# Rescheduling of the attention phase: key and value hand-off, value buffers, first maxima, and the spread of the first weight job over steps

A Trainium2 kernel in raw Bass, reviewed for correctness before it was run.

## The reference

~~~python
import numpy as np
import jax
import jax.numpy as jnp
def _softmax(x, axis=-1):
    return jax.nn.softmax(x, axis=axis)
def _gelu(x):
    return jax.nn.gelu(x, approximate=True)
def _silu(x):
    return jax.nn.silu(x)
def _sigmoid(x):
    return jax.nn.sigmoid(x)
def _layernorm(x, axis=-1, eps=1e-05):
    m = jnp.mean(x, axis=axis, keepdims=True)
    v = jnp.var(x, axis=axis, keepdims=True)
    return (x - m) / jnp.sqrt(v + eps)
def _scatter_add(tgt, idx, src, axis=0):
    return tgt.at[idx].add(src)
def _segment_sum(src, seg, n):
    return jax.ops.segment_sum(src, seg, n)
kernel_name = 'mk_xattn_ffn_d1_seqx_r4_d72389'
def setup_inputs(seed: int=0):
    np.random.seed(seed)
    _w = jnp.asarray
    def _rec_inputs():
        import jax
        import jax.numpy as jnp
        _rk = jax.random.key(seed)
        x = -0.0003929 + 0.9999 * jax.random.normal(jax.random.fold_in(_rk, 1), (16, 128, 1024), jnp.float32)
        _lenS = 128 - jax.random.randint(jax.random.fold_in(_rk, 7), (16,), 0, max(1, 128 // 4) + 1, jnp.int32)
        _lenS2 = 128 - jax.random.randint(jax.random.fold_in(_rk, 8), (16,), 0, max(1, 128 // 4) + 1, jnp.int32)
        _ctx_1024P = jax.random.normal(jax.random.fold_in(_rk, 11), (16, 16, 256), jnp.float32)
        _ctx_1024c = jax.random.dirichlet(jax.random.fold_in(_rk, 511), 0.3 * jnp.ones((16,), jnp.float32), (16, 128))
        _ctx_1024t = jnp.einsum('bsk,bkd->bsd', _ctx_1024c, _ctx_1024P)
        _ctx_1024t = _ctx_1024t * jax.lax.rsqrt(jnp.mean(jnp.square(_ctx_1024t)) + 1e-12) * 0.953939
        ctx_1024 = -1.39393e-06 + 0.999914 * (_ctx_1024t + 0.3 * jax.random.normal(jax.random.fold_in(_rk, 611), (16, 128, 256), jnp.float32))
        return (x, ctx_1024)
    x, ctx_1024 = _rec_inputs()
    def _L0_xattn_setup():
        import jax, jax.numpy as jnp
        import numpy as np
        import math
        DIM_V = 128
        key = jax.random.key(seed)
        k1, k2, k3, k4, k5, k6 = jax.random.split(key, 6)
        B, C, N, M = (8, DIM_V, 1024, 256)
        pcd_up = jax.random.normal(k1, (B, C, N), dtype=jnp.float32)
        pcd_down = jax.random.normal(k2, (B, C, M), dtype=jnp.float32)
        s = 1.0 / math.sqrt(C)
        Wq = jax.random.normal(k3, (C, C), dtype=jnp.float32) * s
        Wk = jax.random.normal(k4, (C, C), dtype=jnp.float32) * s
        Wv = jax.random.normal(k5, (C, C), dtype=jnp.float32) * s
        Wskip = jax.random.normal(k6, (C, C), dtype=jnp.float32) * s
        return {'pcd_up': pcd_up, 'pcd_down': pcd_down, 'Wq': Wq, 'Wk': Wk, 'Wv': Wv, 'Wskip': Wskip}
    _L0_xattn_all = _L0_xattn_setup()
    _L0_xattn_in = {k: v for k, v in _L0_xattn_all.items() if k in ('Wq', 'Wk', 'Wv', 'Wskip')}
    del _L0_xattn_all
    def _L0_ffn_setup():
        import jax, jax.numpy as jnp
        import numpy as np
        GROUP = 64
        def dequantize(W_q, scale, zero):
            out, half = W_q.shape
            hi = W_q >> 4 & 15
            lo = W_q & 15
            w = jnp.stack([hi, lo], axis=-1).reshape(out, half * 2).astype(scale.dtype)
            w = w.reshape(out, -1, GROUP)
            w = (w - zero[:, :, None]) * scale[:, :, None]
            return w.reshape(out, half * 2)
        key = jax.random.key(seed)
        ks = jax.random.split(key, 10)
        hidden, inter = (1024, 2752)
        B, S = (4, 256)
        x = jax.random.normal(ks[0], (B, S, hidden), dtype=jnp.float32)
        gate_Wq = jax.random.randint(ks[1], (inter, hidden // 2), 0, 64, dtype=jnp.int32)
        up_Wq = jax.random.randint(ks[2], (inter, hidden // 2), 0, 64, dtype=jnp.int32)
        down_Wq = jax.random.randint(ks[3], (hidden, inter // 2), 0, 64, dtype=jnp.int32)
        gate_scale = jax.random.uniform(ks[4], (inter, hidden // GROUP)) * 0.01 + 0.0001
        gate_zero = jax.random.uniform(ks[5], (inter, hidden // GROUP)) * 15.0
        up_scale = jax.random.uniform(ks[6], (inter, hidden // GROUP)) * 0.01 + 0.0001
        up_zero = jax.random.uniform(ks[7], (inter, hidden // GROUP)) * 15.0
        down_scale = jax.random.uniform(ks[8], (hidden, inter // GROUP)) * 0.01 + 0.0001
        down_zero = jax.random.uniform(ks[9], (hidden, inter // GROUP)) * 15.0
        return {'x': x, 'gate_Wq': gate_Wq, 'up_Wq': up_Wq, 'down_Wq': down_Wq, 'gate_scale': gate_scale, 'gate_zero': gate_zero, 'up_scale': up_scale, 'up_zero': up_zero, 'down_scale': down_scale, 'down_zero': down_zero}
    _L0_ffn_all = _L0_ffn_setup()
    _L0_ffn_in = {k: v for k, v in _L0_ffn_all.items() if k in ('gate_Wq', 'up_Wq', 'down_Wq', 'gate_scale', 'gate_zero', 'up_scale', 'up_zero', 'down_scale', 'down_zero')}
    del _L0_ffn_all
    return {'x': x, 'ctx_1024': ctx_1024, 'L0_xattn_Wq': _L0_xattn_in['Wq'], 'L0_xattn_Wk': _L0_xattn_in['Wk'], 'L0_xattn_Wv': _L0_xattn_in['Wv'], 'L0_xattn_Wskip': _L0_xattn_in['Wskip'], 'L0_ffn_gate_Wq': _L0_ffn_in['gate_Wq'], 'L0_ffn_up_Wq': _L0_ffn_in['up_Wq'], 'L0_ffn_down_Wq': _L0_ffn_in['down_Wq'], 'L0_ffn_gate_scale': _L0_ffn_in['gate_scale'], 'L0_ffn_gate_zero': _L0_ffn_in['gate_zero'], 'L0_ffn_up_scale': _L0_ffn_in['up_scale'], 'L0_ffn_up_zero': _L0_ffn_in['up_zero'], 'L0_ffn_down_scale': _L0_ffn_in['down_scale'], 'L0_ffn_down_zero': _L0_ffn_in['down_zero']}
def reference(x, ctx_1024, L0_xattn_Wq, L0_xattn_Wk, L0_xattn_Wv, L0_xattn_Wskip, L0_ffn_gate_Wq, L0_ffn_up_Wq, L0_ffn_down_Wq, L0_ffn_gate_scale, L0_ffn_gate_zero, L0_ffn_up_scale, L0_ffn_up_zero, L0_ffn_down_scale, L0_ffn_down_zero):
    import jax
    import jax.numpy as jnp
    def _L0_xattn_ref(pcd_up, pcd_down, Wq, Wk, Wv, Wskip):
        import jax, jax.numpy as jnp
        import numpy as np
        import math
        DIM_V = 128
        q = jnp.einsum('oc,bcn->bon', Wq, pcd_up)
        k = jnp.einsum('oc,bcm->bom', Wk, pcd_down)
        v = jnp.einsum('oc,bcm->bom', Wv, pcd_down)
        C = q.shape[1]
        scale = jnp.sqrt(jnp.asarray(C, dtype=q.dtype))
        energy = jnp.einsum('bcn,bcm->bnm', q, k) / scale
        attention = jax.nn.softmax(energy, axis=-1)
        x = jnp.einsum('bnm,bcm->bcn', attention, v)
        skip = jnp.einsum('oc,bcn->bon', Wskip, pcd_up)
        return skip + x
    def _L0_ffn_ref(x, gate_Wq, up_Wq, down_Wq, gate_scale, gate_zero, up_scale, up_zero, down_scale, down_zero):
        import jax, jax.numpy as jnp
        import numpy as np
        GROUP = 64
        def dequantize(W_q, scale, zero):
            out, half = W_q.shape
            hi = W_q >> 4 & 15
            lo = W_q & 15
            w = jnp.stack([hi, lo], axis=-1).reshape(out, half * 2).astype(scale.dtype)
            w = w.reshape(out, -1, GROUP)
            w = (w - zero[:, :, None]) * scale[:, :, None]
            return w.reshape(out, half * 2)
        Wg = dequantize(gate_Wq, gate_scale, gate_zero)
        Wu = dequantize(up_Wq, up_scale, up_zero)
        Wd = dequantize(down_Wq, down_scale, down_zero)
        g = jnp.einsum('bsh,ih->bsi', x, Wg)
        u = jnp.einsum('bsh,ih->bsi', x, Wu)
        h = jax.nn.silu(g) * u
        return jnp.einsum('bsi,hi->bsh', h, Wd)
    x = x + _L0_xattn_ref(_layernorm(x, axis=-1), ctx_1024, L0_xattn_Wq, L0_xattn_Wk, L0_xattn_Wv, L0_xattn_Wskip)
    x = x + _L0_ffn_ref(_layernorm(x, axis=-1), L0_ffn_gate_Wq, L0_ffn_up_Wq, L0_ffn_down_Wq, L0_ffn_gate_scale, L0_ffn_gate_zero, L0_ffn_up_scale, L0_ffn_up_zero, L0_ffn_down_scale, L0_ffn_down_zero)
    return x
_drawn_inputs = setup_inputs
def setup_inputs(seed=0):
    import zlib
    import numpy as np
    out = dict(_drawn_inputs(seed))
    spreads = {}
    factors = {}
    for name, (base, spread) in spreads.items():
        noise = np.random.default_rng([zlib.crc32(name.encode()), seed]).standard_normal(out[name].shape)
        drawn = base * np.exp(spread * noise) if base else spread * noise
        out[name] = jnp.asarray(drawn.astype(out[name].dtype))
    for name, factor in factors.items():
        out[name] = (out[name] * factor).astype(out[name].dtype)
    return out
~~~

## The kernel before

This version passed the check below.

Parts that the change does not touch are left out, as marked.

~~~python
from contextlib import ExitStack
import numpy as np
import concourse.bass as bass
from concourse import mybir
F32 = mybir.dt.float32
F16 = mybir.dt.float16
BF16 = mybir.dt.bfloat16
I32 = mybir.dt.int32
ALU = mybir.AluOpType
ACT = mybir.ActivationFunctionType
X_AXIS = mybir.AxisListType.X
P = 128
B, C, N = 16, 128, 1024
M = 256
INTER = 2752
GROUP = 64
EPS = 1e-5
NT = N // P
NTH = NT // 2
H = N // 2
TOK = B * C
J = N // 256
PAIRS = INTER // 256
HALF = P // 2
WARM_UP = 10
JW = 1024
QG = P // (GROUP // 2)
NOUT = 512
# ... lines 29 to 31 left out
NOP = 7
A11, S3H, A12, S2H, S1H, A22, S4H = range(7)
B11, B21, B22, T1D, T3D, T4D, T2D = range(7)
GROUPS = 2
QUADS = 4
GT = TOK // GROUPS
XROWS = 5
STAGES = 4
# ... lines 40 to 45 left out
STEPS = B + 1
LAST = B // 2 - 1
XNS2 = 4
LATE = [(LAST - 1, X21), (LAST, X12), (LAST, X22), (LAST, X11), (LAST, X21)]
UNITS = [u for i in range(STEPS) for u in map(block_of_step, (i, i), ("between", "after")) if u] + LATE
NTH_UNIT = {u: n for n, u in enumerate(UNITS)}
NTH_SPLIT = {u: n for n, u in enumerate(u for u in UNITS if u[1] != X12)}
SUMS = [T3, T1, T2, T4]
# ... lines 54 to 67 left out
RING = [4, 5, 7]
USES = [("keys", 0)] + [use for i in range(STEPS) for use in uses_of_step(i)]
NTH_USE = {use: n for n, use in enumerate(USES)}
XNS = 3
LATER = 2
def build(nc, x, ctx_in, att_weights, packed, grids, scales, zeros, out):
    ctx = ExitStack()
    with ctx:
        def sb(name, shape, dt):
            return ctx.enter_context(nc.sbuf_tensor(name, shape, dt))
        def sem(name):
            return ctx.enter_context(nc.semaphore(name))
# ... lines 80 to 108 left out
        xn2 = park[:, 3072:7168].rearrange("p (s n) -> p s n", s=XNS2)
        x12 = more[:, :].rearrange("p (c r) -> p c r", c=8)
        last_columns = xt[:, :, :, :, :].rearrange("p u a j t -> p u (a j) t").bitcast(F32)[:, :, :, (GT - P) // 2:]
        def mixed(k, u):
            if k < LAST:
                return last_columns[:, u, :, :]
            return stage[:, 1:3, :].rearrange("p s (h c r) -> p (s h) c r", h=2, c=8)[:, u - T1, :, :]
        def xt_of(k, u, part):
            return xt[:, u, part, :, P * k:P * k + P]
        spare = w_gu1[:, :, :, :].rearrange("p a o n -> p (a o n)").bitcast(F32)
        ctx_sb = spare[:, 1024:1536].rearrange("p (s m) -> p s m", s=2)
        kk = spare[:, 1536:2048].rearrange("p (s m) -> p s m", s=2)
        v_t = spare[:, 2048:2560].rearrange("p (s h c) -> p s h c", s=2, h=2)
        w_att = spare[:, 2560:3072].rearrange("p (w c) -> p w c", w=4)
        qk_t = spare[:, 3072:3200]
        spare_acc = xt[:, T2:T4 + 1, :, :, :].rearrange("p u a j t -> p (u a j t)").bitcast(F32).rearrange(
            "p (s n) -> p s n", n=N)
        def acc(t):
            return spare_acc[:, t, :] if t < B - STAGES else stage[:, t % STAGES, :]
        def row(b):
            return stage[:, b % XROWS, :] if b % XROWS < STAGES else spare[:, 0:1024]
        pow2 = sb("pow2", [P, 16], F32)
        pow2_tmp = sb("pow2_tmp", [P, 8], F32)
        ident = sb("ident", [P, P], F32)
        stats = sb("stats", [P, 2, 2, 6], F32)
# ... lines 134 to 142 left out
        ps = ctx.enter_context(nc.psum_tensor("ps", [P, 8, 512], F32))
        ps_e = [ps[:, 2 * f:2 * f + 2, :].rearrange("p b (t m) -> p (b t) m", m=M) for f in range(2)]
        ps_o = ps[:, 6, :]
        ps_m = ps[:, 7, :]
        def ring_bank(use):
            return ps[:, RING[NTH_USE[use] % 3], :] if use in NTH_USE else ps_m
        s_weights_in = sem("s_weights_in")
# ... lines 150 to 157 left out
        s_add11 = [sem("s_add11_0"), sem("s_add11_1")]
        s_add12 = [[sem(f"s_add12_{g}_{n}") for n in range(QUADS)] for g in range(2)]
        s_add2 = [sem("s_add2_0"), sem("s_add2_1")]
        s_acc_in = [sem(f"s_acc_in{n}") for n in range(B)]
        s_out = sem("s_out")
        s_last = sem("s_last")
        s_const = sem("s_const")
        s_extreme = sem("s_extreme")
        s_extreme_all = sem("s_extreme_all")
        s_pow2 = sem("s_pow2")
        s_qk = sem("s_qk")
        s_qk_sb = sem("s_qk_sb")
        s_kv = sem("s_kv")
        s_kk_sb = sem("s_kk_sb")
        s_vt_sb = sem("s_vt_sb")
        s_stat = [sem("s_stat1"), sem("s_stat2")]
        s_mv = [sem("s_mv1"), sem("s_mv2")]
        s_eps = sem("s_eps")
        s_rstd = [sem("s_rstd1"), sem("s_rstd2")]
        s_xn = sem("s_xn")
        s_xn2 = sem("s_xn2")
        s_mixed = sem("s_mixed")
        s_first_energy = sem("s_first_energy")
        s_first_max = sem("s_first_max")
        s_energy = sem("s_energy")
# ... lines 183 to 250 left out
        block = ctx.enter_context(nc.Block())
        def wait(eng, s, count):
            if not isinstance(count, int) or count > 0:
                eng.wait_ge(s, count)
        @block.sync
        def _(sp):
            def load_batch(i):
                k, par = i // 2, i % 2
                if i >= 2:
                    if i > 2:
                        sp.wait_ge(s_x_in[par], 16 * k - 16 * (par == 0))
                    wait(sp, s_kv, i - 1)
                if i >= XROWS:
                    sp.wait_ge(s_xn2, i - XROWS + 1)
                    sp.wait_ge(s_store[i % XROWS], 16 * (i // XROWS))
                b = batch_of(i)
                if i == 0:
                    for h in range(2):
                        cols = slice(H * h, H * h + H)
                        sp.dma_start(row(0)[:, cols], x[b, :, cols]).then_inc(s_first_x_in[h], 16)
                sp.dma_start(ctx_sb[:, par, :], ctx_in[b, :, :]).then_inc(s_ctx_in[par], 16)
                if i:
                    sp.dma_start(row(i), x[b, :, :]).then_inc(s_x_in[par], 16)
            def store_batch(i):
                sp.wait_ge(s_res, 2 * i + 2)
                sp.dma_start(out[batch_of(i), :, :], row(i)).then_inc(s_store[i % XROWS], 16)
            def load_grid(job, done):
                wait(sp, s_weight, done)
                for g in range(QG):
                    rows = slice(g * P // QG, (g + 1) * P // QG)
# ... lines 281 to 329 left out
        def _(pool):
# ... lines 331 to 337 left out
            def inverse_deviation(which, b):
                count[0] += 1
                par = b % 2
                wait(pool, s_rstd[which], b)
                pool.wait_ge(s_mv[which], b + 1)
                pool.tensor_tensor(var_eps[:, which:which + 1], mv[:, which, par, 1:2], eps[:, :],
# ... lines 344 to 399 left out
            def fourth_block(group):
                pool.wait_ge(s_h1, 2 * group + 2)
                wait(pool, s_h_lo, 7 * (group - 1) + S1H + 1)
                pool.tensor_tensor(s1h, u1[:, 0, :], u1[:, 1, :], ALU.add).then_inc(s_h_sum1, 1)
            for n in range(XROWS):
# ... lines 405 to 410 left out
        def _(pe):
# ... lines 412 to 418 left out
                    pe.wait_ge(s_prob_t_sb, 4 * b + 2 * f + h + 1)
                elif kind == "keys":
                    pe.wait_ge(s_vt_sb, of[0] + 1)
                elif of[0][1] == X12:
                    pe.wait_ge(s_x12, of[0][0] + 1)
                else:
                    pe.wait_ge(s_xt_lo, NTH_SPLIT[of[0]] + 1)
            def keys_values(b):
                par = b % 2
                bank = ring_bank(("keys", b))
                pe.wait_ge(s_ctx_in[par], 16 * (b // 2) + 16)
                bank_free(("keys", b))
                pe.matmul(bank[:, 0:M], qk_t, ctx_sb[:, par, :], start=True, stop=True)
                for h in range(2):
                    mm = pe.matmul(bank[:, M + C * h:M + C * h + C], ctx_sb[:, par, P * h:P * h + P],
                                   w_att[:, 2, :], start=True, stop=True)
                mm.then_inc(s_kv, 1)
            def probs_transposed(b, f):
                pe.wait_ge(s_prob, 2 * b + f + 1)
                for h in range(2):
                    bank_free(("probs", b, f, h))
                    bank = ring_bank(("probs", b, f, h))
                    for t in range(NTH):
                        mm = pe.transpose(bank[:, P * t:P * t + P],
                                          prob[:, NTH * f + t, P * h:P * h + P], ident[:, :])
                    mm.then_inc(s_prob_t, 1)
            def energies(b, f):
                par = b % 2
                if f == 0:
                    pe.wait_ge(s_kk_sb, b + 1)
                    pe.wait_ge(s_xn, b + 1)
                wait(pe, s_exp, 2 * b + f - 1)
                for t in range(NTH):
                    cols = slice(P * (NTH * f + t), P * (NTH * f + t) + P)
                    mm = pe.matmul(ps_e[f][:, t, :], xn[b % XNS][:, cols], kk[:, par, :], start=True, stop=True)
                    if b == 0 and f == 0 and t == 1:
                        mm.then_inc(s_first_energy, 1)
                mm.then_inc(s_energy, 1)
            def block_transposed(unit):
                k, u = unit
# ... lines 459 to 467 left out
                for j in range(J):
                    odd = u in (X21, X22)
                    of = xn2[:, (2 * k + int(second)) % XNS2, 256 * j + odd:256 * j + 256:2]
                    mm = pe.transpose(bank[:, P * j:P * j + P], of, ident[:, :])
                mm.then_inc(s_xt_ps, 1)
            def values(b, f):
                par = b % 2
                wait(pe, s_res, 2 * b + f)
                pe.matmul(ps_o, w_att[:, 3, :], xn[b % XNS][:, H * f:H * f + H], start=True, stop=False)
                if f == 0:
                    pe.wait_ge(s_vt_sb, b + 1)
                for h in range(2):
                    pe.wait_ge(s_prob_t_sb, 4 * b + 2 * f + h + 1)
                    mm = pe.matmul(ps_o, v_t[:, par, h, :], prob_t[:, f, h, :], start=False, stop=(h == 1))
                mm.then_inc(s_att, 1)
            pe.wait_ge(s_const, 4)
            for _ in range(WARM_UP):
                pe.matmul(ps_o[:, 0:P], ident[:, :], ident[:, :], start=True, stop=True)
            pe.wait_ge(s_weights_in, 16)
            pe.matmul(ps_m[:, 0:C], w_att[:, 1, :], w_att[:, 0, :], start=True, stop=True).then_inc(s_qk, 1)
            pe.wait_ge(s_qk_sb, 1)
            pe.wait_ge(s_more_weights_in, 16)
            keys_values(0)
            for i in range(B):
                if i != 1:
                    energies(i, 0)
# ... lines 494 to 508 left out
                probs_transposed(i, 0)
            def product(e, g, w, xb, bank, fresh):
                cols = slice(512 * g, 512 * g + 512)
                n = 0
# ... lines 513 to 518 left out
            def instance(n, e, g, lo, after):
                a, b, c = (ps[:, k, :] for k in range(3))
                if g == 0:
                    pe.wait_ge(s_weight_lo, lo + 1)
                wait(pe, s_silu0, n)
                product(e, g, W11, X11, a, True).then_inc(s_p1, 1)
                after(0)
                if g == 0:
                    pe.wait_ge(s_weight_lo, lo + 3)
                wait(pe, s_c21, n)
                product(e, g, S2, T2, b, True).then_inc(s_p6, 1)
                after(1)
                pe.wait_ge(s_m1, n + 1)
                product(e, g, W12, X21, a, False).then_inc(s_c11, 1)
                after(2)
                pe.wait_ge(s_u1, n + 1)
                product(e, g, S3, T3, b, False).then_inc(s_p7, 1)
                after(3)
                if g == 0:
                    pe.wait_ge(s_weight_lo, lo + 4)
                wait(pe, s_c12, n)
                product(e, g, S1, T1, c, True).then_inc(s_p5, 1)
                after(4)
                pe.wait_ge(s_u2, n + 1)
                product(e, g, W22, T4, b, False).then_inc(s_p4, 1)
                after(5)
                pe.wait_ge(s_c22, n + 1)
                product(e, g, S4, X22, c, False).then_inc(s_p3, 1)
                after(6)
            def down_product(bank, h, w, k, fresh):
                rows = slice(P * k, P * k + P)
                pe.matmul(bank, h_hi[:, h, rows], w_d[:, 0, w, :], start=fresh, stop=False, skip_group_check=not fresh)
                pe.matmul(bank, h_hi[:, h, rows], w_d[:, 1, w, :], start=False, stop=False, skip_group_check=not fresh)
                return pe.matmul(bank, h_lo[:, h, rows], w_d[:, 0, w, :], start=False, stop=True,
                                 skip_group_check=not fresh)
            def down_gap(group, at, lo=None):
                def h_ready(k, block):
                    if k == 0:
# ... lines 557 to 560 left out
                def p1(k):
                    h_ready(k, A11)
                    w_ready(k, 1)
                    wait(pe, s_out21, 4 * group + k - 1)
                    down_product(ps[:, 3 + k % 2, :], A11, B11, k, True).then_inc(s_down1, 1)
                def p2(k):
                    h_ready(k, A12)
                    w_ready(k, 2)
                    wait(pe, s_out11, 4 * group + k)
                    down_product(ps[:, 7, :], A12, B21, k, True).then_inc(s_down2, 1)
                def p6(k):
                    h_ready(k, S2H)
                    w_ready(k, 4)
                    pe.wait_ge(s_r1, 4 * group + k + 1)
                    down_product(ps[:, 3 + k % 2, :], S2H, T2D, k, False).then_inc(s_down6, 1)
                def p5(k):
                    h_ready(k, S1H)
                    wait(pe, s_out12, 4 * group + k - 1)
                    down_product(ps[:, 5 + k % 2, :], S1H, T1D, k, True).then_inc(s_down5, 1)
                def p7(k):
                    pe.wait_ge(s_r6, 4 * group + k + 1)
                    down_product(ps[:, 3 + k % 2, :], S3H, T3D, k, False).then_inc(s_down7, 1)
                def p4(k):
                    h_ready(k, A22)
                    pe.wait_ge(s_r7, 4 * group + k + 1)
                    down_product(ps[:, 3 + k % 2, :], A22, T4D, k, False).then_inc(s_down4, 1)
                def p3(k):
                    h_ready(k, S4H)
# ... lines 589 to 655 left out
            def y_shared(g):
# ... lines 657 to 659 left out
                else:
                    pe.wait_ge(s_c12, n0 + 2)
                y_term(2 * g, W11, X11, True).then_inc(s_y_shared, 1)
            def y_second(g):
                if g == 0:
# ... lines 665 to 667 left out
                y_term(2 * g + 1, W11, T1, True)
                y_term(2 * g + 1, W12, X22, False).then_inc(s_y, 1)
            def y_first(g):
                pe.wait_ge(s_y_copy, g + 1)
                y_term(2 * g, W12, X21, False).then_inc(s_y, 1)
            def last_bank(t, oh):
                return (6, 4, 2, 0)[t % 4] + oh
# ... lines 675 to 694 left out
            def last_halves(t):
# ... lines 696 to 698 left out
                for oh in range(2):
                    o, half = slice(NOUT * oh, NOUT * oh + NOUT), slice(HALF * oh, HALF * oh + HALF)
                    pe.matmul(ps[:, last_bank(t, oh), :], hy_lo[half, rows], w_last[half, oh, 1, o],
                              start=False, stop=True, skip_group_check=True).then_inc(s_down, 1)
            y_shared(0)
            y_shared(1)
# ... lines 705 to 709 left out
            for t in range(0, B, 2):
                last_down(t)
                last_down(t + 1)
                last_halves(t)
                last_halves(t + 1)
        @block.scalar
        def _(act):
            act.dma_start(w_att[:, 0:2, :], att_weights[:, 0:2, :]).then_inc(s_weights_in, 16)
            act.dma_start(w_att[:, 2:4, :], att_weights[:, 2:4, :]).then_inc(s_more_weights_in, 16)
            act.wait_ge(s_qk, 1)
            act.copy(qk_t, ps_m[:, 0:C]).then_inc(s_qk_sb, 1)
            def keys_out(b):
                act.wait_ge(s_kv, b + 1)
                act.mul(kk[:, b % 2, :], ring_bank(("keys", b))[:, 0:M], float(C) ** -0.5).then_inc(s_kk_sb, 1)
            def values_out(b):
                wait(act, s_att, 2 * b - 2)
                act.copy(v_t[:, b % 2, :, :], ring_bank(("keys", b))[:, M:M + 2 * C].rearrange(
                    "p (h c) -> p h c", h=2)).then_inc(s_vt_sb, 1)
            def probs_out(b, f):
                for h in range(2):
                    act.wait_ge(s_prob_t, 4 * b + 2 * f + h + 1)
                    act.copy(prob_t[:, f, h, :], ring_bank(("probs", b, f, h))).then_inc(s_prob_t_sb, 1)
            def exponentials(b, f):
                if b or f:
                    act.wait_ge(s_max, 2 * b + f + 1)
                for t in range(NTH):
                    if b == 0 and f == 0 and t % 2 == 0:
                        act.wait_ge((s_first_max, s_max)[t // 2], 1)
                    ex = act.activation(prob[:, NTH * f + t, :], ps_e[f][:, t, :], ACT.Exp,
                                        bias=neg_max[:, f, t:t + 1], accum_out=total[:, f, t:t + 1])
                ex.then_inc(s_exp, 1)
            def block_hi(unit):
# ... lines 742 to 744 left out
                if u == X12:
                    wait(act, s_mixed, nth_sum(k - 1, T1) + 1)
                    act.copy(more[:, :], bank).then_inc(s_x12, 1)
                else:
                    act.copy(xt_of(k, u, 0), bank.rearrange("p (j r) -> p j r", j=J)).then_inc(s_xt_hi, 1)
            def sum_hi(k, u):
                act.wait_ge(s_mixed, nth_sum(k, u) + 1)
# ... lines 752 to 761 left out
            def step(i):
# ... lines 763 to 769 left out
                if i == 0:
                    keys_out(1)
                if i < B:
                    normalize_probs(i, 0)
                if i >= 1:
                    probs_out(i - 1, 1)
                if i < B:
                    exponentials(i, 1)
                if block_of_step(i, "after"):
                    block_hi(block_of_step(i, "after"))
                if 0 < i < B - 1:
                    keys_out(i + 1)
                if i % 2 == 0 and k >= 0:
                    sum_hi(k, T3)
                elif k >= 1:
                    sum_hi(k - 1, T2)
                if i + 1 < B:
                    values_out(i + 1)
                if i < B:
                    probs_out(i, 0)
                if i < B:
                    normalize_probs(i, 1)
            def w_hi(e, first, n):
                return w_gu[e][:, 0, first:first + n, :].rearrange("p o n -> p (o n)")
            q = quant[:, :].bitcast(F32)
            r = raw[:, :].bitcast(F32)
            def plain_hi(weight, e):
                act.wait_ge(s_weight, weight + 1)
                act.copy(w_hi(e, W11, 1), q[:, 0:512]).then_inc(s_weight_hi, 1)
                act.wait_ge(s_weight, weight + 2)
                act.copy(w_hi(e, W12, 2), r).then_inc(s_weight_hi, 1)
            def mixed_hi(comb, e, half):
                act.wait_ge(s_comb, comb + 3 + half)
                act.copy(w_hi(e, (S2, S4)[half], 2), (q, r)[half]).then_inc(s_weight_hi, 1)
            def down_plain_hi(j, free):
                wait(act, s_down3, free)
                act.wait_ge(s_weight, 2 * j + 1)
                act.copy(w_d[:, 0, B11, :], q[:, 0:512]).then_inc(s_weight_hi, 1)
                act.wait_ge(s_weight, 2 * j + 2)
                act.copy(w_d[:, 0, B21:B22 + 1, :].rearrange("p k o -> p (k o)"), r).then_inc(s_weight_hi, 1)
            def down_mixed_hi(j, half):
                act.wait_ge(s_comb, 4 * j + 2 * half + 2)
                first = (T1D, T4D)[half]
                act.copy(w_d[:, 0, first:first + 2, :].rearrange("p k o -> p (k o)"), (q, r)[half]
                         ).then_inc(s_weight_hi, 1)
            keys_out(0)
            values_out(0)
            for i in range(STEPS):
                step(i)
                if i == 9:
                    plain_hi(0, 0)
                elif i == 13:
                    mixed_hi(0, 0, 0)
                    mixed_hi(0, 0, 1)
            def m1_copy(n):
                act.wait_ge(s_p1, n + 1)
                wait(act, s_h0, n)
                act.copy(m1s, ps[:, 0, :]).then_inc(s_m1, 1)
            def silu0(n, e, lo):
                act.wait_ge(s_c11, n + 1)
                wait(act, s_h_lo, lo)
                act.activation(act_h[:, e, :], ps[:, 0, :], ACT.Silu, scale=pow2[:, 8:9]).then_inc(s_silu0, 1)
            def silu1(n, e):
                act.wait_ge(s_c12, n + 1)
                act.activation(u1[:, e, :], u1[:, e, :], ACT.Silu, scale=pow2[:, 8:9]).then_inc(s_silu1, 1)
            def h_block_hi(group, block):
# ... lines 836 to 848 left out
                used = {A11: s_down1, S3H: s_down7, A12: s_down2, A22: s_down4, S1H: s_down5, S2H: s_down6,
                        S4H: s_down3}[block]
                wait(act, used, QUADS * group)
                act.copy(h_hi[:, block, :], src).then_inc(s_h_hi, 1)
            def scaled(dst, bank):
                return act.activation(dst, ps[:, bank, :], ACT.Copy, scale=pow2[:, 10:11])
            def down_gap(group, g, at):
# ... lines 856 to 869 left out
                else:
                    if k < QUADS:
# ... lines 872 to 876 left out
                        else:
                            wait(act, s_add12[1][(2, 3, 1)[k]], 8 * group)
                        scaled(part12[g][k], 3 + k % 2).then_inc(s_r6, 1)
                    if k >= 1:
# ... lines 881 to 1003 left out
            def hx_block_hi(at):
                act.wait_ge((s_h0, s_h1)[at % 2], n0 + at // 2 + 1)
                act.copy(hx_hi[:, 512 * at:512 * at + 512], (act_h, u1)[at % 2][:, at // 2, :]).then_inc(s_hx_hi, 1)
            silu1(n0 - 1, 1)
            m1_copy(n0)
# ... lines 1009 to 1016 left out
            for nib, src in enumerate((q, r)):
                act.wait_ge(s_weight, 6 * PAIRS + 3 + nib)
                act.copy(w_hi(1, nib, 1), src[:, 0:512]).then_inc(s_weight_hi, 1)
            down_gap(last, 1, 5)
            down_gap(last, 1, 6)
# ... lines 1022 to 1030 left out
            act.wait_ge(s_down3, 2 * QUADS * PAIRS)
            act.wait_ge(s_weight, 6 * PAIRS + 5)
            act.copy(w_last[:, 0, 0, :], q).then_inc(s_weight_hi, 1)
            hx_block_hi(2)
            def y_copy(g):
                act.wait_ge(s_y_shared, g + 1)
                act.copy(y_kept[g], ps[:, 2 * g, :]).then_inc(s_y_copy, 1)
            def y_silu(at):
                if at % 2:
# ... lines 1040 to 1048 left out
            def y_hi(at):
                cols = slice(512 * at, 512 * at + 512)
                act.wait_ge(s_yh, at + 1)
                act.copy(hy_hi[HALF:P, cols], act_h[0:HALF, at % 2, :])
                act.copy(hy_hi[0:HALF, cols], act_h[0:HALF, at % 2, :]).then_inc(s_yhi, 1)
            def y_lo_up(at):
                cols = slice(512 * at, 512 * at + 512)
                act.wait_ge(s_ylo, at + 1)
                act.copy(hy_lo[HALF:P, cols], hy_lo[0:HALF, cols]).then_inc(s_ylo_up, 1)
            silu1(n0 + 1, 1)
            y_copy(0)
# ... lines 1060 to 1062 left out
            y_hi(0)
            act.wait_ge(s_weight, 6 * PAIRS + 6)
            act.copy(w_last[:, 0, 1, :], q).then_inc(s_weight_hi, 1)
            act.copy(w_last[HALF:P, 1, 1, :], q[HALF:P, :]).then_inc(s_weight_up, 1)
            y_silu(1)
            y_lo_up(0)
# ... lines 1069 to 1075 left out
        def _(dve):
            def extremes():
                dve.wait_ge(s_grids_in, 96)
                for k in range(6):
                    last = dve.tensor_reduce(pow2[:, k:k + 1], grids_all[:, k, :], X_AXIS, ALU.max,
                                             apply_absolute_value=True)
                last.then_inc(s_extreme, 1)
            def after(ins):
                count[0] += 1
                ins.then_inc(s_pow2, 1)
                dve.wait_ge(s_pow2, count[0])
            count = [0]
            def powers_of_two():
                dve.wait_ge(s_extreme_all, 1)
                after(dve.tensor_tensor(pow2_tmp[:, 0:4:3], pow2_tmp[:, 0:4:3], pow2_tmp[:, 1:5:3], ALU.max))
                after(dve.tensor_scalar(pow2_tmp[:, 3:6:2], pow2_tmp[:, 3:6:2], 15.0, None, ALU.add))
                after(dve.tensor_tensor(pow2_tmp[:, 0:3:2], pow2_tmp[:, 0:3:2], pow2_tmp[:, 3:6:2], ALU.mult))
                after(dve.tensor_scalar(pow2_tmp[:, 6:8], pow2_tmp[:, 0:3:2], 2.0 ** -60, None, ALU.max))
                bits = pow2_tmp[:, 6:8].bitcast(I32)
                after(dve.tensor_scalar(bits, bits, 0x7F800000, None, ALU.bitwise_and))
                after(dve.reciprocal(pow2[:, 6:8], pow2_tmp[:, 6:8]))
                after(dve.tensor_scalar(pow2[:, 9:10], pow2[:, 6:7], 2.0 ** -21, None, ALU.mult))
                after(dve.tensor_scalar(pow2[:, 6:7], pow2[:, 6:7], 2.0 ** 12, None, ALU.mult))
                after(dve.tensor_scalar(pow2[:, 7:8], pow2[:, 7:8], 2.0 ** 12, None, ALU.mult))
                after(dve.tensor_scalar(pow2[:, 8:9], pow2_tmp[:, 6:7], 2.0 ** -12, None, ALU.mult))
                after(dve.tensor_tensor(pow2[:, 10:11], pow2_tmp[:, 6:7], pow2_tmp[:, 6:7], ALU.mult))
                after(dve.tensor_scalar(pow2[:, 10:11], pow2[:, 10:11], pow2_tmp[:, 7:8], 2.0 ** -3,
                                        ALU.mult, ALU.mult))
            def wait_carrier():
                dve.memset(carrier[:, :], 0.0)
            def row_stats(which, b):
                wait_carrier()
                for k in range(2):
# ... lines 1109 to 1116 left out
            def normalize(which, b):
                dve.wait_ge(s_rstd[which], b + 1)
                if which == 0 and b >= XNS:
                    dve.wait_ge(s_att, 2 * (b - XNS) + 2)
                if which == 1 and b >= XNS2:
                    dve.wait_ge(s_xt_ps, NTH_UNIT[(b - XNS2) // 2, X22 if b % 2 else X21] + 1)
# ... lines 1123 to 1125 left out
            def x_arrived(i):
                if i:
                    dve.wait_ge(s_x_in[i % 2], 16 * (i // 2 + i % 2))
            def maxima(b, f):
                if b == 0 and f == 0:
                    dve.wait_ge(s_first_energy, 1)
# ... lines 1132 to 1137 left out
                dve.wait_ge(s_energy, 2 * b + f + 1)
                dve.tensor_reduce(neg_max[:, f, :], ps_e[f], X_AXIS, ALU.max, negate=True).then_inc(s_max, 1)
            def block_lo(unit):
                k, u = unit
                dve.wait_ge(s_xt_hi, NTH_SPLIT[unit] + 1)
                bank = ring_bank(("block", unit)).rearrange("p (j r) -> p j r", j=J)
                dve.tensor_tensor(xt_of(k, u, 1), bank, xt_of(k, u, 0), ALU.subtract).then_inc(s_xt_lo, 1)
            def sum_of_blocks(k, u):
                unit = (k, {T3: X22, T1: X11, T2: X11, T4: X21}[u])
                bank = ring_bank(("block", unit)).rearrange("p (c r) -> p c r", c=8)
                dve.wait_ge(s_xt_hi, NTH_SPLIT[unit] + 1)
                if k < LAST:
                    wait(dve, s_sum_lo, nth_sum(k - 1, u) + 1)
                else:
                    for n in (1, 2):
# ... lines 1153 to 1162 left out
                for t in {X12: (), X22: (T3,), X11: (T1, T2), X21: (T4,)}[u]:
                    sum_of_blocks(k, t)
                if u != X12:
                    block_lo(unit)
            def add_attention(b, f):
                dve.wait_ge(s_att, 2 * b + f + 1)
                part = row(b)[:, H * f:H * f + H]
                dve.tensor_tensor(part, ps_o, part, ALU.add).then_inc(s_res, 1)
            def inverse_total(b, f):
                dve.wait_ge(s_exp, 2 * b + f + 1)
                dve.reciprocal(inv_total[:, f, :], total[:, f, :]).then_inc(s_inv, 1)
            def step(i, meanwhile=None):
                if i < B:
                    maxima(i, 0)
                if block_of_step(i, "between"):
                    block_done(block_of_step(i, "between"))
                if i >= 2:
                    normalize(1, i - 2)
                if i < B:
                    inverse_total(i, 0)
                if i >= 1:
                    add_attention(i - 1, 0)
                if 1 <= i and i + 1 < B:
                    normalize(0, i + 1)
                if 0 < i < B:
# ... lines 1188 to 1210 left out
            def nibbles(src, lo):
                wait(dve, s_weight_lo, lo)
                dve.tensor_scalar(q_int, src, 4, 15, ALU.logical_shift_right, ALU.bitwise_and).then_inc(s_nibble, 1)
                dve.tensor_scalar(src, src, 15, None, ALU.bitwise_and).then_inc(s_nibble, 1)
            def minus_zero(t_int, n, cols=slice(0, JW)):
                dve.wait_ge(s_nibble, n)
                dve.tensor_tensor(t_int.bitcast(F32)[:, cols], t_int[:, cols], grid[:, 1, cols],
                                  ALU.subtract).then_inc(s_minus_zero, 1)
            def times_scale(t, n, power, cols=slice(0, JW)):
                dve.wait_ge(s_minus_zero, n)
                dve.scalar_tensor_tensor(out=t[:, cols], in0=t[:, cols], scalar=pow2[:, power:power + 1],
                                         in1=grid[:, 0, cols], op0=ALU.mult, op1=ALU.mult).then_inc(s_weight, 1)
            def lo_of(dst, src, hi, n):
                dve.wait_ge(s_weight_hi, n)
                dve.tensor_tensor(dst, src, hi, ALU.subtract).then_inc(s_weight_lo, 1)
            def plain_lo(e, hi):
# ... lines 1227 to 1233 left out
            def second_sums(comb):
# ... lines 1235 to 1237 left out
                dve.tensor_tensor(r0_, r0_, q0, ALU.subtract).then_inc(s_comb, 1)
            def mixed_lo(e, hi, half=None):
                if half != 1:
                    lo_of(w_half(e, 1, S2, 2), q, w_half(e, 0, S2, 2), hi + 3)
# ... lines 1242 to 1252 left out
            def down_second_sums(j):
# ... lines 1254 to 1257 left out
                dve.tensor_tensor(r0_, r0_, r1, ALU.subtract).then_inc(s_comb, 1)
            def down_mixed_lo(j, half):
                first = (T1D, T4D)[half]
                lo_of(w_d[:, 1, first:first + 2, :].rearrange("p k o -> p (k o)"), (q, r)[half],
                      w_d[:, 0, first:first + 2, :].rearrange("p k o -> p (k o)"), 4 * j + 3 + half)
            def job_nibbles(j):
                dve.wait_ge(s_raw_in, 16 * j + 16)
                nibbles(r_int, 4 * j)
            def job_minus(j):
                dve.wait_ge(s_grid_in, 16 * QG * (j + 1))
                minus_zero(q_int, 2 * j + 1)
                minus_zero(r_int, 2 * j + 2)
            def job_scale(j, power):
                times_scale(q, 2 * j + 1, power)
                times_scale(r, 2 * j + 2, power)
            for b in range(2):
                x_arrived(b)
                row_stats(0, b)
                normalize(0, b)
            def first_raw():
                dve.wait_ge(s_raw_in, 16)
                nibbles(r_int, 0)
            def first_minus(nib):
                dve.wait_ge(s_grid_in, 16 * QG)
                minus_zero((q_int, r_int)[nib], nib + 1)
            def second_job():
                job_nibbles(1)
                job_minus(1)
            first_job = {
                2: powers_of_two,
                4: first_raw,
                5: lambda: first_minus(0),
                6: lambda: first_minus(1),
                7: lambda: times_scale(q, 1, 6),
                8: lambda: times_scale(r, 2, 6),
                11: lambda: plain_lo(0, 0),
                12: lambda: first_sums(0, 0),
                13: lambda: second_sums(0),
                14: lambda: mixed_lo(0, 0),
                16: second_job,
            }
            step(0, extremes)
            for i in range(1, STEPS):
                step(i, first_job.get(i))
            def u1_out(n, e, sums):
                dve.wait_ge(s_p6, n + 1)
                dve.wait_ge(s_m1, n + 1)
                wait(dve, s_h_sum, sums)
                dve.tensor_tensor(u1[:, e, :], ps[:, 1, :], m1s, ALU.add).then_inc(s_u1, 1)
            def u2_out(n):
                dve.wait_ge(s_p7, n + 1)
                wait(dve, s_h1, n)
                dve.tensor_tensor(u2, ps[:, 1, :], m1s, ALU.add).then_inc(s_u2, 1)
            def c22_out(n):
# ... lines 1312 to 1331 left out
            def h_block_lo(group, block):
# ... lines 1333 to 1335 left out
                dve.tensor_tensor(h_lo[:, block, :], src, h_hi[:, block, :], ALU.subtract).then_inc(s_h_lo, 1)
            def add_to(part, bank):
                return dve.scalar_tensor_tensor(out=part, in0=ps[:, bank, :], scalar=pow2[:, 10:11], in1=part,
                                                op0=ALU.mult, op1=ALU.add)
# ... lines 1340 to 1357 left out
            def last_sum(group):
                dve.wait_ge(s_h1, 2 * group + 1)
                wait(dve, s_h_lo, 7 * (group - 1) + S2H + 1)
                dve.tensor_tensor(s3h, act_h[:, 0, :], u1[:, 0, :], ALU.subtract).then_inc(s_h_sum, 1)
            def first_sums_of_h(group):
# ... lines 1363 to 1625 left out
def kernel(x, ctx_1024, L0_xattn_Wq, L0_xattn_Wk, L0_xattn_Wv, L0_xattn_Wskip, L0_ffn_gate_Wq, L0_ffn_up_Wq,
# ... lines 1627 to 1640 left out
    def down_layout(a, rows):
        a = np.asarray(a).T
        x0, y0 = PAIRS * rows, PAIRS * rows + rows // 2
        return a[:x0].reshape(PAIRS, 1, rows, N), np.tile(a[x0:y0], (2, 1))[None], np.tile(a[y0:], (4, 1))[None]
# ... lines 1645 to 1666 left out
    args = [nc.dram_tensor(k, a.shape, mybir.dt.from_np(a.dtype), kind="ExternalInput").ap()
            for k, a in arrays.items()]
    out = nc.dram_tensor("out", (B, C, N), F32, kind="ExternalOutput").ap()
# ... lines 1670 to 1673 left out
~~~

## The change

The change shortens the waits between engines in the attention phase. ScalarE may scale the keys of a batch as soon as the key product is done, under a new semaphore `s_keys`, and a third `v_t` buffer lets the values be copied out earlier. The first score maxima move ahead of the second normalization, and the power-of-two set-up, the plain weight split and the mixed weight split are each spread over two steps so that no single step carries the whole job.

~~~diff
--- before.py
+++ after.py
@@ -117,9 +117,9 @@
             return xt[:, u, part, :, P * k:P * k + P]
         spare = w_gu1[:, :, :, :].rearrange("p a o n -> p (a o n)").bitcast(F32)
         ctx_sb = spare[:, 1024:1536].rearrange("p (s m) -> p s m", s=2)
         kk = spare[:, 1536:2048].rearrange("p (s m) -> p s m", s=2)
-        v_t = spare[:, 2048:2560].rearrange("p (s h c) -> p s h c", s=2, h=2)
+        v_t = [spare[:, at:at + 256].rearrange("p (h c) -> p h c", h=2) for at in (2048, 2304, 3200)]
         w_att = spare[:, 2560:3072].rearrange("p (w c) -> p w c", w=4)
         qk_t = spare[:, 3072:3200]
         spare_acc = xt[:, T2:T4 + 1, :, :, :].rearrange("p u a j t -> p (u a j t)").bitcast(F32).rearrange(
             "p (s n) -> p s n", n=N)
@@ -166,8 +166,9 @@
         s_extreme_all = sem("s_extreme_all")
         s_pow2 = sem("s_pow2")
         s_qk = sem("s_qk")
         s_qk_sb = sem("s_qk_sb")
+        s_keys = sem("s_keys")
         s_kv = sem("s_kv")
         s_kk_sb = sem("s_kk_sb")
         s_vt_sb = sem("s_vt_sb")
         s_stat = [sem("s_stat1"), sem("s_stat2")]
@@ -427,9 +428,9 @@
                 par = b % 2
                 bank = ring_bank(("keys", b))
                 pe.wait_ge(s_ctx_in[par], 16 * (b // 2) + 16)
                 bank_free(("keys", b))
-                pe.matmul(bank[:, 0:M], qk_t, ctx_sb[:, par, :], start=True, stop=True)
+                pe.matmul(bank[:, 0:M], qk_t, ctx_sb[:, par, :], start=True, stop=True).then_inc(s_keys, 1)
                 for h in range(2):
                     mm = pe.matmul(bank[:, M + C * h:M + C * h + C], ctx_sb[:, par, P * h:P * h + P],
                                    w_att[:, 2, :], start=True, stop=True)
                 mm.then_inc(s_kv, 1)
@@ -477,9 +478,9 @@
                 if f == 0:
                     pe.wait_ge(s_vt_sb, b + 1)
                 for h in range(2):
                     pe.wait_ge(s_prob_t_sb, 4 * b + 2 * f + h + 1)
-                    mm = pe.matmul(ps_o, v_t[:, par, h, :], prob_t[:, f, h, :], start=False, stop=(h == 1))
+                    mm = pe.matmul(ps_o, v_t[b % 3][:, h, :], prob_t[:, f, h, :], start=False, stop=(h == 1))
                 mm.then_inc(s_att, 1)
             pe.wait_ge(s_const, 4)
             for _ in range(WARM_UP):
                 pe.matmul(ps_o[:, 0:P], ident[:, :], ident[:, :], start=True, stop=True)
@@ -718,13 +719,14 @@
             act.dma_start(w_att[:, 2:4, :], att_weights[:, 2:4, :]).then_inc(s_more_weights_in, 16)
             act.wait_ge(s_qk, 1)
             act.copy(qk_t, ps_m[:, 0:C]).then_inc(s_qk_sb, 1)
             def keys_out(b):
-                act.wait_ge(s_kv, b + 1)
+                act.wait_ge(s_keys, b + 1)
                 act.mul(kk[:, b % 2, :], ring_bank(("keys", b))[:, 0:M], float(C) ** -0.5).then_inc(s_kk_sb, 1)
             def values_out(b):
-                wait(act, s_att, 2 * b - 2)
-                act.copy(v_t[:, b % 2, :, :], ring_bank(("keys", b))[:, M:M + 2 * C].rearrange(
+                act.wait_ge(s_kv, b + 1)
+                wait(act, s_att, 2 * b - 4)
+                act.copy(v_t[b % 3], ring_bank(("keys", b))[:, M:M + 2 * C].rearrange(
                     "p (h c) -> p h c", h=2)).then_inc(s_vt_sb, 1)
             def probs_out(b, f):
                 for h in range(2):
                     act.wait_ge(s_prob_t, 4 * b + 2 * f + h + 1)
@@ -778,27 +780,30 @@
                 if block_of_step(i, "after"):
                     block_hi(block_of_step(i, "after"))
                 if 0 < i < B - 1:
                     keys_out(i + 1)
+                    values_out(i + 1)
                 if i % 2 == 0 and k >= 0:
                     sum_hi(k, T3)
                 elif k >= 1:
                     sum_hi(k - 1, T2)
-                if i + 1 < B:
-                    values_out(i + 1)
+                if i == 0:
+                    values_out(1)
                 if i < B:
                     probs_out(i, 0)
                 if i < B:
                     normalize_probs(i, 1)
             def w_hi(e, first, n):
                 return w_gu[e][:, 0, first:first + n, :].rearrange("p o n -> p (o n)")
             q = quant[:, :].bitcast(F32)
             r = raw[:, :].bitcast(F32)
-            def plain_hi(weight, e):
-                act.wait_ge(s_weight, weight + 1)
-                act.copy(w_hi(e, W11, 1), q[:, 0:512]).then_inc(s_weight_hi, 1)
-                act.wait_ge(s_weight, weight + 2)
-                act.copy(w_hi(e, W12, 2), r).then_inc(s_weight_hi, 1)
+            def plain_hi(weight, e, half=None):
+                if half != 1:
+                    act.wait_ge(s_weight, weight + 1)
+                    act.copy(w_hi(e, W11, 1), q[:, 0:512]).then_inc(s_weight_hi, 1)
+                if half != 0:
+                    act.wait_ge(s_weight, weight + 2)
+                    act.copy(w_hi(e, W12, 2), r).then_inc(s_weight_hi, 1)
             def mixed_hi(comb, e, half):
                 act.wait_ge(s_comb, comb + 3 + half)
                 act.copy(w_hi(e, (S2, S4)[half], 2), (q, r)[half]).then_inc(s_weight_hi, 1)
             def down_plain_hi(j, free):
@@ -815,13 +820,12 @@
             keys_out(0)
             values_out(0)
             for i in range(STEPS):
                 step(i)
-                if i == 9:
-                    plain_hi(0, 0)
-                elif i == 13:
-                    mixed_hi(0, 0, 0)
-                    mixed_hi(0, 0, 1)
+                if i in (9, 10):
+                    plain_hi(0, 0, i - 9)
+                elif i in (13, 14):
+                    mixed_hi(0, 0, i - 13)
             def m1_copy(n):
                 act.wait_ge(s_p1, n + 1)
                 wait(act, s_h0, n)
                 act.copy(m1s, ps[:, 0, :]).then_inc(s_m1, 1)
@@ -1084,16 +1088,17 @@
                 count[0] += 1
                 ins.then_inc(s_pow2, 1)
                 dve.wait_ge(s_pow2, count[0])
             count = [0]
-            def powers_of_two():
+            def first_powers():
                 dve.wait_ge(s_extreme_all, 1)
                 after(dve.tensor_tensor(pow2_tmp[:, 0:4:3], pow2_tmp[:, 0:4:3], pow2_tmp[:, 1:5:3], ALU.max))
                 after(dve.tensor_scalar(pow2_tmp[:, 3:6:2], pow2_tmp[:, 3:6:2], 15.0, None, ALU.add))
                 after(dve.tensor_tensor(pow2_tmp[:, 0:3:2], pow2_tmp[:, 0:3:2], pow2_tmp[:, 3:6:2], ALU.mult))
                 after(dve.tensor_scalar(pow2_tmp[:, 6:8], pow2_tmp[:, 0:3:2], 2.0 ** -60, None, ALU.max))
                 bits = pow2_tmp[:, 6:8].bitcast(I32)
                 after(dve.tensor_scalar(bits, bits, 0x7F800000, None, ALU.bitwise_and))
+            def second_powers():
                 after(dve.reciprocal(pow2[:, 6:8], pow2_tmp[:, 6:8]))
                 after(dve.tensor_scalar(pow2[:, 9:10], pow2[:, 6:7], 2.0 ** -21, None, ALU.mult))
                 after(dve.tensor_scalar(pow2[:, 6:7], pow2[:, 6:7], 2.0 ** 12, None, ALU.mult))
                 after(dve.tensor_scalar(pow2[:, 7:8], pow2[:, 7:8], 2.0 ** 12, None, ALU.mult))
@@ -1171,9 +1176,9 @@
             def inverse_total(b, f):
                 dve.wait_ge(s_exp, 2 * b + f + 1)
                 dve.reciprocal(inv_total[:, f, :], total[:, f, :]).then_inc(s_inv, 1)
             def step(i, meanwhile=None):
-                if i < B:
+                if 0 < i < B:
                     maxima(i, 0)
                 if block_of_step(i, "between"):
                     block_done(block_of_step(i, "between"))
                 if i >= 2:
@@ -1272,8 +1277,10 @@
                 times_scale(r, 2 * j + 2, power)
             for b in range(2):
                 x_arrived(b)
                 row_stats(0, b)
+                if b:
+                    maxima(0, 0)
                 normalize(0, b)
             def first_raw():
                 dve.wait_ge(s_raw_in, 16)
                 nibbles(r_int, 0)
@@ -1283,18 +1290,20 @@
             def second_job():
                 job_nibbles(1)
                 job_minus(1)
             first_job = {
-                2: powers_of_two,
+                2: first_powers,
+                3: second_powers,
                 4: first_raw,
                 5: lambda: first_minus(0),
                 6: lambda: first_minus(1),
                 7: lambda: times_scale(q, 1, 6),
                 8: lambda: times_scale(r, 2, 6),
                 11: lambda: plain_lo(0, 0),
                 12: lambda: first_sums(0, 0),
                 13: lambda: second_sums(0),
-                14: lambda: mixed_lo(0, 0),
+                14: lambda: mixed_lo(0, 0, 0),
+                15: lambda: mixed_lo(0, 0, 1),
                 16: second_job,
             }
             step(0, extremes)
             for i in range(1, STEPS):
~~~

## The check

The check is the build for the chip, then a run in the instruction-level simulator with its race detector on. The run must end, and the outputs must be finite and agree with the reference within bounds. The ways it can end:

A. it passes
B. a data race: two accesses to the same memory (SBUF, PSUM or DRAM) that nothing orders, a PSUM bank conflict among them
C. a semaphore race: a wait that different increments can meet, or an increment or clear that is not ordered with a wait and can change what the wait sees
D. deadlock or hang: instructions wait on each other for ever, whether the build finds the cycle, the simulator stops, or the run times out
E. NaN or inf turns up in an output or on the way
F. wrong values: finite, but they differ from the reference by more than the check allows
G. a read of memory that was never written or still holds another tile's data, or an access out of bounds
H. the build refuses the kernel: no space, an operand or instruction that the hardware rules do not allow, or a check of the builder such as low-precision accumulation
I. the chip stops the program with an error

## The review, before the run

**Key and value bank (least trusted).** `keys_values(b)` writes a single PSUM bank, `bank = ring_bank(("keys", b))`. Keys go to columns 0:256 and the two value products to columns 256:384 and 384:512. With fp32 that is exactly one 2 KiB bank, on all 128 partitions.

Before, ScalarE read the bank only after `s_kv`, which the last of the three matmuls increments. Now the first matmul increments `s_keys`, and `keys_out` waits only for `act.wait_ge(s_keys, b + 1)` before `act.mul(kk[...], ring_bank(("keys", b))[:, 0:M], ...)`. Nothing orders that read against the two value matmuls that follow on TensorE.

Batch 0 has no cover. `("keys", 0)` is the first entry of `USES`, so its bank is `RING[0]`, bank 4. ScalarE goes from the `qk_t` copy straight to `keys_out(0)` and is already waiting when `s_keys` rises. TensorE then issues two more matmuls into bank 4 while ScalarE streams 256 columns out of it.

The bytes are disjoint, but the Trainium skill's PSUM page says a TensorE write and a ScalarE read of the same bank and quadrant collide even on disjoint columns. It says such accesses must be guarded by bank, not by address.

The rest of the kernel follows that rule. `s_first_energy` fires at `t == 1`, exactly where `ps_e[0]` leaves its first bank. `sum_of_blocks` waits on `s_xt_hi` so that its bank read follows ScalarE's. The new split is the only shown place that divides a bank by columns.

**`v_t`, three slots.** Slot `b % 3` was last used by batch b-3, whose second half brings `s_att` to 2(b-3)+2 = 2b-4. This matches `wait(act, s_att, 2 * b - 4)`. Batches 0 to 2 need no wait.

The third slot is `spare[:, 3200:3456]`, just after `qk_t`, which ends at 3200. With seven 512-wide operands in two parts, `spare` would hold 3584 words, so it fits. All three slots lie in the lo part of `w_gu1`. VectorE writes that part after the steps, once `add_attention` has waited for the last `s_att`. A hidden user of words 3200 to 3456 cannot be excluded but looks unlikely.

**`kk`, two slots.** `keys_out(i + 1)` follows `exponentials(i, 1)`, so energies of batch i-1 are finished. Safe.

**Counts.** `s_keys` gets one increment per batch and is waited at b+1. `s_kv` keeps its count, and `values_out` waits for b+1. `values_out` runs for 0, for 1 at the end of step 0, and for 2 to 15 in steps 1 to 14: each once, in order. Bank reuse waits on `s_vt_sb`, which follows both reads on ScalarE.

**Maxima moved.** `maxima(0, 0)` now sits after `row_stats(0, 1)`. It needs `energies(0, 0)`, which needs `s_xn` ≥ 1 and `s_kk_sb` ≥ 1; neither depends on `normalize(0, 1)`. `step(0)` skips it, so there is no second increment of `s_max`.

**Weight job.** `plain_hi` halves follow steps 9 and 10, and `plain_lo` is in step 11. `mixed_hi` halves follow steps 13 and 14, with the matching lo halves in steps 14 and 15. Each hi half precedes its lo half by at least the one step that the old mixed split already used, and the `s_weight_hi` order is unchanged. `second_job` in step 16 still follows four `s_weight_lo` increments. The hidden raw load for job 1 may now start one step later. No shown wait makes that a cycle.

**Powers of two.** The chain is cut in two between steps 2 and 3, and `count` carries across. `pow2` is first needed in step 7. Safe.

**Numerics.** The arithmetic is unchanged, so values should not move.

Chances: A 0.20, B 0.70, C 0.01, D 0.03, E 0.01, F 0.02, G 0.01, H 0.01, I 0.01.

Forecast: B.

## The result

The version failed with a data race.

~~~text
PsumBankConflict: PSUM bank conflict (core 0): Activation READ(ps) and the earlier PE WRITE(ps) both use PSUM bank 4, partitions 0-31, and nothing orders them: the earlier instruction is PE instruction #14 and engine Activation is only synchronized with PE instructions through #12. Two engines may not access one 2048-byte PSUM bank within the same 32-partition quadrant at the same time, reads included and whether or not their bytes overlap (here partitions 0-127 on PE and 0-127 on Activation): the bank is one single-ported RAM per partition and the hardware does not arbitrate. On trn2 the NEFF runs to completion and NRT reports TRAINIUM_NC_ERROR_TYPE_PSUM_COLLISION (NRT_EXEC_COMPLETED_WITH_ERR, code 1004), a colliding read can return corrupted data and a colliding Activation or DVE write is mostly dropped; measured for every pairing of a PE write, an Activation read or write and a DVE read or write in one block, clean across quadrants and across banks. Order the two with a semaphore wait, or put them on different banks. (neuron-cc's scheduler fences such pairs, in a pass concourse does not run; Tile serializes the accesses to each PSUM bank.)
Prior Instruction I-1182 :  PE Matmult out=[dt.float32@ps_set+2432:[[4096, 128], [1, 128]]] in=[dt.float32@w_gu1_set+2816:[[3584, 128], [1, 128]], dt.float32@w_gu1_set+1152:[[3584, 128], [1, 128]]] start_tensor_calc=True stop_tensor_calc=True tile_size=(128, 128) tile_position=(0, 0)  update:S[s_kv]++1
Current Instruction I-4008 : ACT Activation wait:S[s_keys]>=1 out=[dt.float32@w_gu1_set+1536:[[3584, 128], [1, 256]]] in=[dt.float32@ps_set+2048:[[4096, 128], [1, 256]], 0, 0.08838834764831845, 0] func=ActivationFunctionType.Identity  update:S[s_kk_sb]++1
~~~

## The repair

A later version passed the same check. Against the failing version:

~~~diff
--- before.py
+++ after.py
@@ -161,19 +161,18 @@
         s_acc_in = [sem(f"s_acc_in{n}") for n in range(B)]
         s_out = sem("s_out")
         s_last = sem("s_last")
         s_const = sem("s_const")
         s_extreme = sem("s_extreme")
         s_extreme_all = sem("s_extreme_all")
         s_pow2 = sem("s_pow2")
         s_qk = sem("s_qk")
         s_qk_sb = sem("s_qk_sb")
-        s_keys = sem("s_keys")
         s_kv = sem("s_kv")
         s_kk_sb = sem("s_kk_sb")
         s_vt_sb = sem("s_vt_sb")
         s_stat = [sem("s_stat1"), sem("s_stat2")]
         s_mv = [sem("s_mv1"), sem("s_mv2")]
         s_eps = sem("s_eps")
         s_rstd = [sem("s_rstd1"), sem("s_rstd2")]
         s_xn = sem("s_xn")
         s_xn2 = sem("s_xn2")
@@ -423,19 +422,19 @@
                 elif of[0][1] == X12:
                     pe.wait_ge(s_x12, of[0][0] + 1)
                 else:
                     pe.wait_ge(s_xt_lo, NTH_SPLIT[of[0]] + 1)
             def keys_values(b):
                 par = b % 2
                 bank = ring_bank(("keys", b))
                 pe.wait_ge(s_ctx_in[par], 16 * (b // 2) + 16)
                 bank_free(("keys", b))
-                pe.matmul(bank[:, 0:M], qk_t, ctx_sb[:, par, :], start=True, stop=True).then_inc(s_keys, 1)
+                pe.matmul(bank[:, 0:M], qk_t, ctx_sb[:, par, :], start=True, stop=True)
                 for h in range(2):
                     mm = pe.matmul(bank[:, M + C * h:M + C * h + C], ctx_sb[:, par, P * h:P * h + P],
                                    w_att[:, 2, :], start=True, stop=True)
                 mm.then_inc(s_kv, 1)
             def probs_transposed(b, f):
                 pe.wait_ge(s_prob, 2 * b + f + 1)
                 for h in range(2):
                     bank_free(("probs", b, f, h))
                     bank = ring_bank(("probs", b, f, h))
@@ -714,22 +713,21 @@
                 last_halves(t)
                 last_halves(t + 1)
         @block.scalar
         def _(act):
             act.dma_start(w_att[:, 0:2, :], att_weights[:, 0:2, :]).then_inc(s_weights_in, 16)
             act.dma_start(w_att[:, 2:4, :], att_weights[:, 2:4, :]).then_inc(s_more_weights_in, 16)
             act.wait_ge(s_qk, 1)
             act.copy(qk_t, ps_m[:, 0:C]).then_inc(s_qk_sb, 1)
             def keys_out(b):
-                act.wait_ge(s_keys, b + 1)
+                act.wait_ge(s_kv, b + 1)
                 act.mul(kk[:, b % 2, :], ring_bank(("keys", b))[:, 0:M], float(C) ** -0.5).then_inc(s_kk_sb, 1)
             def values_out(b):
-                act.wait_ge(s_kv, b + 1)
                 wait(act, s_att, 2 * b - 4)
                 act.copy(v_t[b % 3], ring_bank(("keys", b))[:, M:M + 2 * C].rearrange(
                     "p (h c) -> p h c", h=2)).then_inc(s_vt_sb, 1)
             def probs_out(b, f):
                 for h in range(2):
                     act.wait_ge(s_prob_t, 4 * b + 2 * f + h + 1)
                     act.copy(prob_t[:, f, h, :], ring_bank(("probs", b, f, h))).then_inc(s_prob_t_sb, 1)
             def exponentials(b, f):
                 if b or f:
~~~

## Which parts matter

Each of these was run through the same check:

- only the part of the repair at lines 432 to 432 (from `pe.matmul(bank[:, 0:M], qk_t, ctx_sb[:, par, :], start=True, stop=True`) of the failing version: deadlocked ("DeadlockException: Deadlock detected! / simulate(): machine quiescent with 36 timeline(s) still parked — deadlock: /   core 0 I-1184: parked on SemWait { wait: SyncWait { sync_type: semaphore, id: 154, ant_name: Some("s_kk_sb"), wait_mode: sem_ge_imm, wait_value: Some(1), wait_reg: None }, receive_overhead_ns: 12 }")
- only the part of the repair at lines 723 to 726 (from `act.wait_ge(s_keys, b + 1)`) of the failing version: passed the check

## Why

**The fault.** `keys_values(b)` fills one PSUM bank with three matmuls: the keys into `bank[:, 0:M]`, then two value products into the columns from `M` on. Before the change, `keys_out` waited for `s_kv`, which the third matmul increments. The change puts `.then_inc(s_keys, 1)` on the first matmul and makes `keys_out` wait with `act.wait_ge(s_keys, b + 1)`. That wait covers the key matmul only. The two value matmuls write the same bank, and for batch 0 nothing orders ScalarE's read against them.

**How the message comes about.** `("keys", 0)` is the first entry of `USES`, so its bank is `RING[0]`, bank 4, which starts at fp32 word 4 · 512 = 2048 of `ps`.

- The earlier instruction writes `ps_set+2432`, which is bank 4, column 384. It reads `w_gu1_set+2816`, which is `w_att[:, 2, :]`, and `w_gu1_set+1152`, the second half of `ctx_sb[:, 0, :]`. It updates `s_kv`. It is therefore the `h = 1` value matmul of `keys_values(0)`.
- The current instruction reads 256 words at `ps_set+2048`, writes `w_gu1_set+1536`, which is `kk[:, 0, :]`, and waits for `s_keys` ≥ 1. It is the `act.mul` of `keys_out(0)`.

The instruction numbers agree. Counting from 1 on TensorE, ten warm-up matmuls, the `qk_t` product as #11, the keys as #12 and the two value products as #13 and #14 give the message's "only synchronized with PE instructions through #12". #13 is as unordered as #14; the message names the later one. The columns 0:256 and 384:512 do not overlap, and the message says that this does not matter.

The `s_kv` wait in the new `values_out` cannot help, since ScalarE reaches it after `keys_out(0)`.

**What removes it.** The part at lines 723 to 726, run alone, passed. It returns `keys_out` to `act.wait_ge(s_kv, b + 1)` and drops the same wait from `values_out`. `s_kv` rises with the third matmul, and the Trainium skill's PSUM page says that matmuls complete in program order, so all three writes are over when ScalarE reads. This is a cure: the two accesses are really ordered. The wait dropped from `values_out` was made redundant, because `keys_out(b)` comes before `values_out(b)` on the same engine. Keeping it was not run.

**What does not.** The part at line 432 only removes the increment. Alone it deadlocked. On TensorE, `keys_values(0)` comes first, then `energies(0, 0)`, which waits for `s_kk_sb` ≥ 1. On ScalarE, `keys_out(0)` would raise `s_kk_sb`, but it waits first for `s_keys`, which nothing increments any more. The message shows the wait on `s_kk_sb`; the ScalarE side is read from the code. With the wait moved, this line and the declaration of `s_keys` are clean-up.

The third `v_t` slot, the earlier `maxima(0, 0)` and the spread weight job remain in the version that passed, so they are not at fault.

**Not settled.** The tool stopped at batch 0, so whether later batches would also be flagged is not shown. Keeping the early key read by placing keys and values in different banks was not run.

## On a chip

It could do harm on a chip: the Trainium skill's PSUM page reports that a TensorE write and a ScalarE read of one bank and quadrant at the same time raise `PSUM_COLLISION` (status 1004), disjoint columns included, and that colliding reads mostly return wrong data, here the keys in `kk`. The tool message also gives code 1004, whether or not the bytes overlap, and says that a colliding read can return corrupted data. Whether the two instructions would really overlap in time in this kernel is not shown.

## The review in hindsight

The review was right in letter, place and trip. The deciding step was to ask which of the three matmuls `s_keys` follows, and then to see that the other two write the same bank: "Nothing orders that read against the two value matmuls that follow on TensorE." It computed bank 4 from `RING[0]` and picked batch 0; the message names bank 4, and its wait for `s_keys` ≥ 1 shows batch 0. It did not let the disjoint columns close the question, and it used the bank rule.

There is a small flaw. "TensorE then issues two more matmuls into bank 4 while ScalarE streams 256 columns out of it" states an overlap in time. The code shows only that nothing forbids the overlap, and the message claims no more than that.

The `v_t` slots, the moved maxima and the split weight job, in which it found no fault, are all kept in the version that passed.

## What to carry to other kernels

When a semaphore is moved to an earlier instruction so that a reader can start sooner, list every later access of the producing engine, reads included, to the same PSUM bank and quadrants that does not itself wait for that read. The wait must cover the last of them, because engines collide by bank and 32-partition quadrant, not by column. To read a part early, the other parts must go to a different bank or quadrant, or their writes must wait for the read. When such a semaphore is taken out again, change its waits along with its increments: removing the increment alone deadlocked here.
